# Two cross-attention layers with a quantised and a spiking feed-forward block

A Trainium2 kernel in raw Bass, and a series of changes to it. Each change is traced through the code, then its result is given.

For each layer, `fold_weights` turns the value or the output weights and folds the two, transposes the first context groups, splits them into a high and a low part (`Chi`, `Clo`) and re-tiles them into `Vhi` and `Vlo`. `attention` then makes keys and values, takes the softmax over 77 keys and adds the result to `X` over 64 batches, with rings such as `ST` and `V` between the engines. `quantised_ffn` follows layer 0 and `spiking_ffn` follows layer 1. Each phase is a block with one stream per engine: semaphores order work inside a block, and the engines meet between blocks. Layer 0's attention semaphores are listed in `p["spent"]`, and `quantised_ffn` clears that range before layer 1 uses the numbers again.

## The inputs

The reference program's inputs, by name, type and shape:

~~~text
x: float32 [64, 128, 128]
ctx_1024: float32 [64, 77, 128]
mask_BxS2_bf1: bool [64, 77]
g_xattn: float32 [2]
g_ffn: float32 [2]
L0_xattn_Wq: float32 [128, 1024]
L0_xattn_Wk: float32 [128, 1024]
L0_xattn_Wv: float32 [128, 1024]
L0_xattn_Wo: float32 [1024, 128]
L0_xattn_bo: float32 [128]
L0_ffn_W_in: float32 [128, 512]
L0_ffn_b_in: float32 [512]
L0_ffn_W_out: float32 [512, 128]
L0_ffn_b_out: float32 [128]
L1_xattn_Wq: float32 [1024, 128]
L1_xattn_Wkv: float32 [2048, 128]
L1_xattn_Wout: float32 [128, 1024]
L1_xattn_b_out: float32 [128]
L1_ffn_W_fc: float32 [512, 128]
L1_ffn_W_proj: float32 [128, 512]
~~~

## The kernel

This version passes the check below. Parts that the changes do not touch are left out, as marked.

~~~python
from contextlib import ExitStack
import concourse.bass as bass
import concourse.mybir as mybir
F32 = mybir.dt.float32
F32R = mybir.dt.float32r
BF16 = mybir.dt.bfloat16
U8 = mybir.dt.uint8
ALU = mybir.AluOpType
ACT = mybir.ActivationFunctionType
X_AXIS = mybir.AxisListType.X
BATCH, QUERIES, KEYS, CH = 64, 128, 77, 128
HEADS, HEAD_DIM, FF = 16, 64, 512
INNER = HEADS * HEAD_DIM
GROUP = 4
GROUPS = BATCH // GROUP
PAIR = 2 * GROUP
HK = HEADS * KEYS
CHUNKS = -(-HK // 128)
LAST = HK - 128 * (CHUNKS - 1)
KEYCOLS = GROUP * KEYS
KEYPAD = KEYS + 1
UNITS = [(0, 6), (6, 12), (12, 16)]
BANKS3 = [(0, 4), (4, 8), (8, CHUNKS)]
TILE_KEYS = 16
TILES = -(-KEYS // TILE_KEYS)
TAIL = KEYS - TILE_KEYS * (TILES - 1)
OCTET = PAIR * KEYS
QUARTERS = 4
BLOCKS = TILES * QUARTERS
PLAN = [3, 3, 3, 3, 3, 3, 2, 0]
RING = 6
VRING = 3
CTX = 4
FC = FF // 128
INNER_CHUNKS = INNER // 128
EPS = 1e-5
ROUND = 1.5 * 2.0 ** 23
MASKED = 2.0 ** 100
STEPS, BETA, THRESHOLD = 5, 0.9, 1.0
RANGE, SCALE = 4, 3
def wait(engine, sem, value):
    if not isinstance(value, int) or value > 0:
        engine.wait_ge(sem, value)
def settle(engine, p):
    engine.wait_ge(p["const"], 4)
def carry(nc, p):
    nc.vector.memset(p["tick"][:, :], 0.0)
def raw_weights(p, w):
    return {n: p["work"][:, INNER * i:INNER * (i + 1)] for i, n in enumerate("qkvo")}
# ... lines 50 to 61 left out
def context_buffers(nc, s, layer):
    c = {"C": s.enter_context(nc.sbuf_tensor(f"C_{layer}", [KEYPAD, CTX, GROUP, CH], F32)),
         "Chi": s.enter_context(nc.sbuf_tensor(f"Chi_{layer}", [128, CTX, KEYCOLS], F32R)),
         "Clo": s.enter_context(nc.sbuf_tensor(f"Clo_{layer}", [128, CTX, KEYCOLS], F32R)),
         "Vhi": s.enter_context(nc.sbuf_tensor(f"Vhi_{layer}", [128, 2, OCTET], F32R)),
         "Vlo": s.enter_context(nc.sbuf_tensor(f"Vlo_{layer}", [128, 2, OCTET], F32R))}
    c["c_in"] = [s.enter_context(nc.semaphore(f"c_in{i}_{layer}")) for i in range(CTX)]
    for n in ("ct_turned", "chi_out", "clo_out", "tiled"):
        c[n] = s.enter_context(nc.semaphore(f"{n}_{layer}"))
    return c
def load_context(sp, c, dram, g):
    sp.dma_start(c["C"][0:KEYS, g % CTX, :, :], dram[g * GROUP:(g + 1) * GROUP].rearrange("b k d -> k b d")
                 ).then_inc(c["c_in"][g % CTX], 16)
def turn_context(nc, p, c, bank, g):
    for b in range(GROUP):
        last = nc.tensor.transpose(bank[:, b * KEYPAD:(b + 1) * KEYPAD], c["C"][0:KEYPAD, g % CTX, b, :],
                                   p["ident"][0:KEYPAD, 0:KEYPAD])
    last.then_inc(c["ct_turned"], 1)
def by_key(x, width):
    return x[:, 0:GROUP * width].rearrange("p (b k) -> p b k", k=width)[:, :, 0:KEYS]
def context_hi(nc, c, bank, g):
    nc.scalar.activation(by_key(c["Chi"][:, g % CTX, :], KEYS), by_key(bank, KEYPAD), ACT.Copy).then_inc(c["chi_out"], 1)
def context_lo(nc, c, bank, g):
    nc.vector.tensor_tensor(by_key(c["Clo"][:, g % CTX, :], KEYS), by_key(bank, KEYPAD),
                            by_key(c["Chi"][:, g % CTX, :], KEYS).bitcast(F32), ALU.subtract).then_inc(c["clo_out"], 1)
def tile_context(nc, pool, c, g):
    pool.wait_ge(c["chi_out"], g + 1)
    pool.wait_ge(c["clo_out"], g + 1)
    side, first, split = (g // 2) % 2, GROUP * (g % 2), TILE_KEYS * (TILES - 1)
    for whole, tiled in ((c["Chi"], c["Vhi"]), (c["Clo"], c["Vlo"])):
        rows = by_key(whole[:, g % CTX, :], KEYS).bitcast(F32)
        body = tiled[:, side, 0:PAIR * split].rearrange("p (t b k) -> p t b k", b=PAIR, k=TILE_KEYS)
        nc.gpsimd.tensor_copy(body[:, :, first:first + GROUP, :],
                              rows[:, :, 0:split].rearrange("p b (t k) -> p t b k", k=TILE_KEYS)
                              ).then_inc(c["tiled"], 1)
        tail = tiled[:, side, PAIR * split:OCTET].rearrange("p (b k) -> p b k", k=TAIL)
        nc.gpsimd.tensor_copy(tail[:, first:first + GROUP, :], rows[:, :, split:KEYS]).then_inc(c["tiled"], 1)
def places(n, half, odd):
    return slice(8 * half + odd, 8 * half + 8, 2) if n == 0 else slice(2 * odd + half, HEADS, 4)
def fold_weights(nc, p, layer, w, loaded, ctx, ctx_dram):
    turn = "v" if "v" in w["turn"] else "o"
    with ExitStack() as tmp:
        raw = raw_weights(p, w)
        heads_first = tmp.enter_context(nc.sbuf_tensor(f"w_hd_{turn}{layer}", [128, INNER_CHUNKS, 128], F32))
        hd = {n: heads_first[:, :, :] if n == turn else raw[n].rearrange("p (j c) -> p j c", c=CH) for n in "vo"}
        gcol = tmp.enter_context(nc.sbuf_tensor(f"gcol{layer}", [128, 1], F32))
        borow = tmp.enter_context(nc.sbuf_tensor(f"borow{layer}", [128, CH], F32))
        banks = [tmp.enter_context(nc.psum_tensor(f"fold_bank{layer}_{i}", [128, 4, 128], F32)) for i in range(4)]
        turn_banks = [tmp.enter_context(nc.psum_tensor(f"turn_bank{layer}_{i}", [128, 4, 128], F32)) for i in range(2)]
        ctx_banks = [tmp.enter_context(nc.psum_tensor(f"ctx_bank{layer}_{i}", [128, 512], F32)) for i in range(2)]
        if layer == 1:
            m_in, bias_made = tmp.enter_context(nc.semaphore("m_in")), tmp.enter_context(nc.semaphore("bias_made"))
            M8 = tmp.enter_context(nc.sbuf_tensor("M8", [BATCH, KEYS], U8))
            MB = tmp.enter_context(nc.sbuf_tensor("MB", [BATCH, HEADS, KEYS], F32))
        sem = {n: tmp.enter_context(nc.semaphore(f"{n}_{layer}")) for n in
# ... lines 117 to 121 left out
        def _(sp):
            if layer == 0:
                load_weights(sp, p, w, loaded, "vo")
            else:
                sp.dma_start(M8[:, :], w["mask"].rearrange("o (b k) -> (o b) k", k=KEYS)).then_inc(m_in, 16)
            for g in range(CTX):
                sp.wait_ge(sem["padded"], g + 1)
                load_context(sp, ctx, ctx_dram, g)
                if layer == 0 and g == 1:
                    load_weights(sp, p, w, loaded, "qk")
            if layer == 0:
                load_x(sp, p, w, 0)
                load_x(sp, p, w, 1)
            else:
                sp.wait_ge(bias_made, 1)
                sp.dma_start(p["bias"], MB[:, :, :].rearrange("b h k -> b (h k)")).then_inc(p["bias_sent"], 16)
                sp.wait_ge(p["bias_sent"], 16)
        @block.gpsimd
        def _(pool):
            if layer == 0:
                nc.gpsimd.memset(p["ident"][:, :], 0.0).then_inc(p["const"], 1)
                nc.gpsimd.memset(p["identb"][:, :], 0.0).then_inc(p["const"], 1)
                nc.gpsimd.memset(p["half"][:, :], -0.5)
                nc.gpsimd.memset(p["ones"][:, :], 1.0)
                nc.gpsimd.memset(p["onesb"][:, :], 1.0)
                pool.wait_ge(p["const"], 2)
                for m in (p["ident"], p["identb"]):
                    nc.gpsimd.affine_select(out=m[:, :], in_=m[:, :], compare_op=ALU.not_equal, fill=1.0, base=0,
                                            pattern=[[-1, 128]], channel_multiplier=1).then_inc(p["const"], 1)
            for g in range(2):
                tile_context(nc, pool, ctx, g)
        @block.tensor
        def _(pe):
            pe.wait_ge(p["const"], 4)
            pe.wait_ge(loaded[turn], 16)
            for half in range(2):
                for j in range(4):
                    c = 4 * half + j
                    last = nc.tensor.transpose(turn_banks[half][:, j, :], raw[turn][:, 128 * c:128 * c + 128],
                                               p["ident"][:, :])
                last.then_inc(sem["turned"], 1)
            for g in range(2):
                pe.wait_ge(ctx["c_in"][g], 16)
                turn_context(nc, p, ctx, ctx_banks[g], g)
            for n in "vo":
                pe.wait_ge(loaded[n], 16)
            pe.wait_ge(sem["turned_out"], 2)
            for half in range(2):
                for j in range(4):
                    for odd in range(2):
                        rows = slice(64 * odd, 64 * odd + 64)
                        last = nc.tensor.matmul(banks[2 * half + odd][:, j, :], hd["v"][rows, 4 * half + j, :],
                                                hd["o"][rows, 4 * half + j, :], start=True, stop=True)
                last.then_inc(sem["folded"], 1)
        @block.scalar
        def _(act):
            act.dma_start(gcol[:, :], w["gate"].partition_broadcast(128)).then_inc(sem["params_in"], 16)
            act.dma_start(borow[:, :], w["bias"].partition_broadcast(128)).then_inc(sem["params_in"], 16)
            for half in range(2):
                act.wait_ge(sem["turned"], half + 1)
                nc.scalar.activation(heads_first[:, 4 * half:4 * half + 4, :], turn_banks[half][:, :, :],
                                     ACT.Copy).then_inc(sem["turned_out"], 1)
            for g in range(2):
                act.wait_ge(ctx["ct_turned"], g + 1)
                context_hi(nc, ctx, ctx_banks[g], g)
            for half in range(2):
                act.wait_ge(sem["folded"], half + 1)
                for odd in range(2):
                    nc.scalar.activation(p["Bhi"][:, places(1, half, odd), :], banks[2 * half + odd][:, :, :],
                                         ACT.Copy).then_inc(sem["hi_done"], 1)
            act.wait_ge(sem["params_in"], 32)
            nc.scalar.activation(p["gate"][:, :], gcol[:, :], ACT.Tanh).then_inc(sem["gate_done"], 1)
        @block.vector
        def _(dve):
            for i in range(CTX):
                nc.vector.memset(ctx["C"][:, i, :, :], 0.0).then_inc(sem["padded"], 1)
            if layer == 1:
                dve.wait_ge(m_in, 16)
                nc.vector.tensor_scalar(MB[:, :, :], M8[:, :].unsqueeze(1).to_broadcast([BATCH, HEADS, KEYS]),
                                        MASKED, -MASKED, ALU.mult, ALU.add).then_inc(bias_made, 1)
            for g in range(2):
                dve.wait_ge(ctx["chi_out"], g + 1)
                context_lo(nc, ctx, ctx_banks[g], g)
            for half in range(2):
                for odd in range(2):
                    dve.wait_ge(sem["hi_done"], 2 * half + odd + 1)
                    heads = places(1, half, odd)
                    nc.vector.tensor_tensor(p["Blo"][:, heads, :], banks[2 * half + odd][:, :, :],
                                            p["Bhi"][:, heads, :].bitcast(F32), ALU.subtract).then_inc(sem["lo_done"], 1)
            dve.wait_ge(sem["gate_done"], 1)
            dve.wait_ge(sem["params_in"], 32)
            nc.vector.tensor_scalar(p["gbias"][:, :], borow[:, :], p["gate"][:, 0:1], None, ALU.mult)
def tile_rows(t):
    return 128 if t < TILES - 1 else PAIR * TAIL
def attention(nc, p, layer, ctx, ctx_dram, w, loaded, ffn=None):
    with ExitStack() as s:
        def sb(name, shape, dt=F32):
            return s.enter_context(nc.sbuf_tensor(f"{name}_{layer}", shape, dt))
        def ps(name, shape):
            return s.enter_context(nc.psum_tensor(f"{name}_{layer}", shape, F32))
        def sem(name):
            handle = s.enter_context(nc.semaphore(f"{name}_{layer}"))
            if layer == 0:
                p["spent"].append(handle.num)
            return handle
        Chi, Clo, Vhi, Vlo = ctx["Chi"], ctx["Clo"], ctx["Vhi"], ctx["Vlo"]
        G = sb("G", [128, 2, GROUP, HEADS, KEYS])
        ST = sb("ST", [128, RING, 512])
        V = [p["work"][:, TILES * 2 * CH * i:TILES * 2 * CH * (i + 1)].rearrange("p (t c) -> p t c", c=2 * CH)
             for i in range(VRING)]
        PT = sb("PT", [128, CHUNKS, QUERIES])
        E = [sb(f"E{i}", [128, HEADS, KEYS]) for i in range(2)]
        PN = [sb(f"PN{i}", [128, HK]) for i in range(2)]
        XN = sb("XN", [128, GROUP, CH])
        XT = sb("XT", [128, 2, GROUP, QUERIES])
        BN = sb("BN", [128, GROUP, 6])
        MV = sb("MV", [128, GROUP, 2])
        VE = sb("VE", [128, GROUP])
        RS = sb("RS", [128, GROUP])
        MX = sb("MX", [128, HEADS])
        SM = sb("SM", [128, HEADS])
        RC = sb("RC", [128, 2, HEADS])
# ... lines 244 to 249 left out
        raw = raw_weights(p, w)
        hd = {n: (E[i][:, :, :].rearrange("p h k -> p (h k)")[:, 0:INNER] if layer == 0 else raw[n]
                  ).rearrange("p (j c) -> p j c", c=CH) for i, n in enumerate("qk")}
        live = CH if layer == 0 else CH - 1
        c_in, ct_turned, chi_out, clo_out, tiled = (ctx[n] for n in ("c_in", "ct_turned", "chi_out", "clo_out", "tiled"))
        if layer == 1:
            bias_in, one_done = [sem("bias_in0"), sem("bias_in1")], sem("one_done")
        score_ready, max_done, shifted, exp_done = sem("score_ready"), sem("max_done"), sem("shifted"), sem("exp_done")
        sum_done, recip_done, prob_ready = sem("sum_done"), sem("recip_done"), sem("prob_ready")
        made, made_out, first_made = sem("made"), sem("made_out"), sem("first_made")
        first_out = [sem("first_out0"), sem("first_out1")]
        sent = [sem(f"sent{i}") for i in range(RING)]
        v_in = [sem(f"v_in{i}") for i in range(VRING)]
        p_turned, p_out = sem("p_turned"), sem("p_out")
        out_ready, x_done, xb_done = sem("out_ready"), sem("x_done"), sem("xb_done")
        bn_done, mv_done, ve_done, rs_done, xn_done = sem("bn_done"), sem("mv_done"), sem("ve_done"), sem("rs_done"), sem("xn_done")
        xt_turned, xt_out = sem("xt_turned"), sem("xt_out")
        bn2_done, mv2_done, ve2_done = sem("bn2_done"), sem("mv2_done"), sem("ve2_done")
        w_turned, w_turned_out, folded = sem("w_turned"), sem("w_turned_out"), sem("folded_a")
        ahi_out, alo_out = sem("ahi_out"), sem("alo_out")
        if layer == 0:
            WT, WQ = sb("WT", [128, FC, 128]), sb("WQ", [128, FC, 128], BF16)
            AM, SC = sb("AM", [128, 2, FC]), sb("SC", [128, 2, FC])
# ... lines 273 to 277 left out
        FIRST = BLOCKS + HEADS
        SCALED, ROUNDED = 4, 5
        OCTETS = BATCH // PAIR
        def products(t):
            keys = [("key", (t % GROUP) * 4 + j) for j in range(4)] if t // GROUP + 1 < GROUPS else []
            octet, n = t // PAIR + 1, t % PAIR
            start = octet * BLOCKS + sum(PLAN[:n])
            values = [("value", start + j) for j in range(PLAN[n])] if octet < OCTETS else []
            out = []
            for j in range(4):
                out += keys[j:j + 1] + values[j:j + 1]
            return out
        MADE = [0]
        for t in range(BATCH):
            MADE.append(MADE[-1] + len(products(t)))
        def sends(n, i):
            return sum(1 for v in range(n) if v % RING == i)
        @block.sync
        def _(sp):
            def send(v):
                octet, t, q = v // BLOCKS, v % BLOCKS // QUARTERS, v % QUARTERS
                rows = tile_rows(t)
                sp.dma_start(p["values"][octet % 2, t, 2 * q:2 * q + 2, 0:rows, :].rearrange("h p c -> p h c"),
                             ST[0:rows, v % RING, :].rearrange("p (h c) -> p h c", c=2 * CH)).then_inc(sent[v % RING], 16)
            def fetch(t):
                octet, b = t // PAIR, t % PAIR
                if b == 0:
                    for i in range(RING):
                        sp.wait_ge(sent[i], 16 * sends((octet + 1) * BLOCKS, i))
                wait(sp, out_ready, t - VRING + 1)
                for n in range(TILES):
                    keys = TILE_KEYS if n < TILES - 1 else TAIL
                    sp.dma_start(V[t % VRING][0:8 * keys, n, :], p["values"][octet % 2, n, :, b * keys:(b + 1) * keys, :]
# ... lines 311 to 326 left out
            for t in range(BATCH):
# ... lines 328 to 333 left out
                if t % GROUP == 0 and group + CTX < GROUPS:
                    sp.wait_ge(ct_turned, group + 1)
                    load_context(sp, ctx, ctx_dram, group + CTX)
                if layer == 1 and t % GROUP == 1 and 1 <= group < GROUPS - 1:
                    sp.wait_ge(score_ready, group * 3 * GROUP)
                    place_bias(group + 1)
                if t % PAIR == 0 and t // PAIR >= 1:
                    for back in range(VRING):
                        last = t - 1 - back
                        sp.wait_ge(v_in[last % VRING], 16 * TILES * (last // VRING + 1))
                for kind, v in products(t):
                    n += 1
# ... lines 346 to 351 left out
        def _(pe):
# ... lines 353 to 381 left out
            def fold(half):
                if layer == 0:
                    pe.wait_ge(w_turned_out, 4)
                else:
                    pe.wait_ge(loaded["k"], 16)
                    pe.wait_ge(centred, 1)
                for j in range(4):
                    for odd in range(2):
                        rows = slice(64 * odd, 64 * odd + 64)
                        last = nc.tensor.matmul(fold_banks[half][odd][:, j, :], hd["k"][rows, 4 * half + j, :],
                                                hd["q"][rows, 4 * half + j, :], start=True, stop=True)
                last.then_inc(folded, 1)
            def later_context(g):
                pe.wait_ge(alo_out, 2)
                pe.wait_ge(c_in[g], 16)
                turn_context(nc, p, ctx, pT[g - 2][:, :, :].rearrange("p j c -> p (j c)"), g)
            pe.wait_ge(tiled, 8)
            for n in range(BLOCKS):
                wait(pe, first_out[n % 2], n // 2 - 1)
                make_values(first_banks[n % 4], n).then_inc(first_made, 1)
                if layer == 0 and n in (4, 6, 8, 10):
                    turn_weight("q" if n < 8 else "k", n // 2 % 2)
                if n == 13:
                    fold(0)
                if n == 15:
                    fold(1)
                if n == 18:
                    later_context(2)
                    later_context(3)
# ... lines 411 to 419 left out
            def slot(t):
# ... lines 421 to 424 left out
                def produce(j):
                    if j < len(todo):
# ... lines 427 to 434 left out
                        else:
                            if t % PAIR == 0:
                                pe.wait_ge(tiled, 8 * (which // BLOCKS + 1))
                            make_values(pP[m % 2], which).then_inc(made, 1)
                def scores(u):
# ... lines 440 to 455 left out
                def turn_probs(n):
# ... lines 457 to 459 left out
                    if n < 2:
                        wait(pe, p_out, (t - 1) * 3 + n - 1 if n else (t - 1) * 3)
                    else:
                        pe.wait_ge(p_out, (t - 1) * 3 + 1)
# ... lines 464 to 469 left out
                def weigh(n):
# ... lines 471 to 473 left out
                    if n == 0:
                        wait(pe, x_done, t - 1)
                        pe.wait_ge(v_in[(t - 1) % VRING], 16 * TILES * ((t - 1) // VRING + 1))
                    pe.wait_ge(p_out, (t - 1) * 3 + n + 1)
                    for c in range(c0, c1):
# ... lines 479 to 492 left out
                if b == 3 and cur and group + CTX < GROUPS:
                    wait(pe, x_done, t - 1)
                    pe.wait_ge(c_in[group % CTX], 16 * (group // CTX + 2))
                    turn_context(nc, p, ctx, pO, group + CTX)
                if layer == 0 and t == 5:
# ... lines 498 to 538 left out
        def _(act):
# ... lines 540 to 553 left out
            def fold_hi(half):
                act.wait_ge(folded, half + 1)
                for odd in range(2):
                    nc.scalar.activation(p["Ahi"][:, places(0, half, odd), :], fold_banks[half][odd], ACT.Copy,
                                         scale=HEAD_DIM ** -0.5).then_inc(ahi_out, 1)
            for n in range(0, BLOCKS, 2):
                act.wait_ge(first_made, n + 1)
# ... lines 561 to 567 left out
            for g in range(2, CTX):
                act.wait_ge(ct_turned, g + 1)
                context_hi(nc, ctx, pT[g - 2][:, :, :].rearrange("p j c -> p (j c)"), g)
            x_out(0)
# ... lines 572 to 574 left out
            def slot(t):
# ... lines 576 to 611 left out
                if b == 3 and cur and group + CTX < GROUPS:
                    act.wait_ge(ct_turned, group + CTX + 1)
                    act.wait_ge(tiled, 4 * (group + 1))
                    context_hi(nc, ctx, pO, group + CTX)
                if layer == 0 and t == 5:
# ... lines 617 to 640 left out
        def _(dve):
# ... lines 642 to 706 left out
            def largest_weights():
# ... lines 708 to 712 left out
                dve.wait_ge(f_step, 1)
                nc.vector.tensor_scalar(AM[:, :, :], AM[:, :, :], 1e-8, None, ALU.max).then_inc(f_step, 1)
                dve.wait_ge(f_step, 2)
                nc.vector.reciprocal(SC[:, :, :], AM[:, :, :]).then_inc(f_step, 1)
# ... lines 717 to 728 left out
            def scale_weights():
                WOUT, inv = ffn["WOUT"], ffn["inv"]
                for c in range(FC):
                    nc.vector.tensor_scalar(WOUT[:, c, :], WOUT[:, c, :], ROUND, inv[:, 1, c:c + 1],
                                            ALU.subtract, ALU.mult)
            def slot(t):
# ... lines 735 to 737 left out
                def row_max(u):
                    if cur:
                        h0, h1 = UNITS[u]
                        dve.wait_ge(score_ready, t * 3 + u + 1)
                        nc.vector.tensor_reduce(MX[:, h0:h1],
                                                pS[u][:, 0:(h1 - h0) * KEYS].rearrange("p (h k) -> p h k", k=KEYS),
                                                X_AXIS, ALU.max).then_inc(max_done, 1)
                def shift(u):
                    if cur:
# ... lines 747 to 778 left out
                if cur:
                    dve.wait_ge(exp_done, (t + 1) * 3)
                    nc.vector.tensor_reduce(SM[:, :], E[t % 2][:, :, :], X_AXIS, ALU.add).then_inc(sum_done, 1)
                    dve.wait_ge(sum_done, t + 1)
                    nc.vector.reciprocal(RC[:, t % 2, :], SM[:, :]).then_inc(recip_done, 1)
                else:
                    residual(BATCH - 1)
                    dve.wait_ge(x_done, BATCH)
                    statistics_after(GROUPS - 1)
            for t in range(BATCH + 1):
                slot(t)
                if layer == 0 and t == 7:
                    largest_weights()
                if layer == 0 and t == 11:
                    round_weights()
                if layer == 0 and t == 15:
                    scale_weights()
        @block.gpsimd
        def _(pool):
            def inverse_deviation(g):
                pool.wait_ge(ve_done, g + 1)
                wait(pool, xn_done, g)
                nc.gpsimd.tensor_tensor(RS[:, :], VE[:, :], p["half"][:, 0:GROUP], ALU.pow).then_inc(rs_done, 1)
            def add_bias(g):
                pool.wait_ge(xn_done, g + 1)
                rows = p["X"][:, g * GROUP:(g + 1) * GROUP, :]
                nc.gpsimd.tensor_tensor(rows, rows, p["gbias"][:, :].unsqueeze(1).to_broadcast([128, GROUP, CH]),
                                        ALU.add).then_inc(xb_done, 1)
            def normalise(t, n):
                k0, k1 = ((0, 32), (32, 64), (64, KEYS))[n]
                e = E[t % 2][:, :, k0:k1]
                out = PN[t % 2][:, HEADS * k0:HEADS * k1]
                if n < 2:
                    e = e.rearrange("p h (t k) -> p t h k", k=TILE_KEYS)
                    out = out.rearrange("p (t h k) -> p t h k", h=HEADS, k=TILE_KEYS)
                    scale = RC[:, t % 2, :].unsqueeze(1).unsqueeze(3).to_broadcast([128, 2, HEADS, TILE_KEYS])
                else:
                    out = out.rearrange("p (h k) -> p h k", k=TAIL)
                    scale = RC[:, t % 2, :].unsqueeze(2).to_broadcast([128, HEADS, TAIL])
                nc.gpsimd.tensor_tensor(out, e, scale, ALU.mult).then_inc(prob_ready, 1)
            def deviation_after(g):
                rows = slice(g * GROUP, (g + 1) * GROUP)
                pool.wait_ge(ve2_done, g + 1)
                nc.gpsimd.tensor_tensor(p["rs"][:, rows], p["rs"][:, rows], p["half"][:, 0:GROUP], ALU.pow)
            if layer == 1:
                pool.wait_ge(loaded["q"], 16)
                body = hd["q"][:, :, 0:CH - 1]
                nc.gpsimd.tensor_tensor(body, body, hd["q"][:, :, CH - 1:CH].to_broadcast([128, INNER_CHUNKS, CH - 1]),
# ... lines 827 to 831 left out
            for t in range(BATCH):
# ... lines 833 to 838 left out
                if b == 3 and group + CTX < GROUPS:
                    later = (group + CTX) // 2
                    wait(pool, made, MADE[PAIR * (later - 2)])
                    tile_context(nc, pool, ctx, group + CTX)
                pool.wait_ge(recip_done, t + 1)
                wait(pool, p_turned, (t - 1) * 3)
                for n in range(3):
                    normalise(t, n)
# ... lines 847 to 849 left out
def quantised_ffn(nc, p, w, next_w, next_loaded, spiking):
    with ExitStack() as s:
        def sb(name, shape, dt=F32):
            return s.enter_context(nc.sbuf_tensor(name, shape, dt))
        def sem(name):
            return s.enter_context(nc.semaphore("f0_" + name))
        HID = sb("HID", [128, GROUPS, FC, 512])
        HALVES = sb("HALVES", [128, 2, FC * 512])
# ... lines 858 to 871 left out
        amax = sb("amax", [128, GROUPS - 1 + FC])
        def half_of(i, first, n):
            return HALVES[:, i, 512 * first:512 * (first + n)]
        XN = [half_of(0, i, 1).rearrange("p (b d) -> p b d", d=CH) for i in range(2)]
        XQ = [half_of(0, 2 + i, 1).rearrange("p (b d) -> p b d", d=CH) for i in range(2)]
        HI = [half_of(1, i, 1).bitcast(BF16)[:, 0:512] for i in range(2)]
        LO = [half_of(1, i, 1).bitcast(BF16)[:, 512:1024] for i in range(2)]
        raw_fc = half_of(1, 2, 1).rearrange("p (c d) -> p c d", d=CH)
        raw_proj = half_of(1, 3, 1)
        HQ = [HALVES[:, i, :].rearrange("p (c n) -> p c n", c=FC) for i in range(2)]
        pX = [s.enter_context(nc.psum_tensor(f"u_px{i}", [128, 512], F32)) for i in range(2)]
        pU = [s.enter_context(nc.psum_tensor(f"u_pu{i}", [128, 512], F32)) for i in range(FC)]
        pF = s.enter_context(nc.psum_tensor("pF", [128, 512], F32))
        pP = s.enter_context(nc.psum_tensor("pP", [128, 512], F32))
# ... lines 886 to 895 left out
        def _(sp):
            sp.dma_start(gcol[:, :], w["gate"].partition_broadcast(128)).then_inc(gate_in, 16)
            sp.dma_start(brow[:, :], w["b_out"].partition_broadcast(128)).then_inc(bias_in, 16)
            with nc.allow_non_contiguous_dma("512 bias values, once"):
                sp.dma_start(b_in[:, :], w["b_in"].rearrange("(c p) -> p c", p=128)).then_inc(up_bias_in, 16)
            sp.dma_start(raw_fc, spiking["W_fc"].rearrange("(c p) d -> p c d", p=128)).then_inc(raw_in, 16)
            sp.dma_start(raw_proj, spiking["W_proj"]).then_inc(raw_in, 16)
            load_weights(sp, p, next_w, next_loaded, "ovqk")
        @block.gpsimd
        def _(pool):
            def normalise(g):
                half, rows = g % 2, slice(g * GROUP, (g + 1) * GROUP)
                if g >= 2:
                    pool.wait_ge(xq_ready, g - 1)
                nc.gpsimd.tensor_tensor(XN[half], p["X"][:, rows, :], p["mv"][:, rows, 0:1].to_broadcast([128, GROUP, CH]),
                                        ALU.subtract).then_inc(centred, 1)
                pool.wait_ge(centred, g + 1)
                nc.gpsimd.tensor_tensor(XN[half], XN[half], p["rs"][:, rows].unsqueeze(2).to_broadcast([128, GROUP, CH]),
                                        ALU.mult).then_inc(xn_ready, 1)
            nc.gpsimd.sem_clear(range(min(p["spent"]), max(p["spent"]) + 1))
            for g in range(GROUPS):
                normalise(g)
            pool.wait_ge(gbias_made, 1)
            for g in range(GROUPS):
                rows = p["X"][:, g * GROUP:(g + 1) * GROUP, :]
                nc.gpsimd.tensor_tensor(rows, rows, gbias[:, :].unsqueeze(1).to_broadcast([128, GROUP, CH]),
                                        ALU.add).then_inc(biased, 1)
        @block.tensor
        def _(pe):
            def across(n):
                nc.tensor.matmul(pX[0][:, 0:128], peak[:, n:n + 1].to_broadcast([128, 128]), p["ident"][:, :],
                                 start=True, stop=True).then_inc(spread, 1)
            def turn(g):
                pe.wait_ge(xq_ready, g + 1)
                for b in range(GROUP):
                    last = nc.tensor.transpose(pX[g % 2][:, 128 * b:128 * b + 128], XQ[g % 2][:, b, :], p["ident"][:, :])
                last.then_inc(xq_turned, 1)
            pe.wait_ge(step_, RANGE)
            across(0)
            turn(0)
            for g in range(GROUPS):
                if g + 1 < GROUPS:
                    turn(g + 1)
                pe.wait_ge(hi_out, g + 1)
                pe.wait_ge(lo_out, g + 1)
                for c in range(FC):
                    wait(pe, gelu_done, g * FC + c - FC + 1)
                    f = slice(128 * c, 128 * c + 128)
                    nc.tensor.matmul(pU[c][:, :], WIN[:, f], HI[g % 2], start=True, stop=False)
                    nc.tensor.matmul(pU[c][:, :], WIN[:, f], LO[g % 2], start=False, stop=True).then_inc(up_ready, 1)
                if g == 1:
                    pe.wait_ge(raw_in, 32)
                    for c in range(FC):
                        n = slice(128 * c, 128 * c + 128)
                        nc.tensor.transpose(pF[:, n], raw_fc[:, c, :], p["ident"][:, :])
                        last = nc.tensor.transpose(pP[:, n], raw_proj[:, n], p["ident"][:, :])
                    last.then_inc(raw_turned, 1)
            pe.wait_ge(step_, RANGE + SCALE + 1)
            across(1)
            for g in range(GROUPS):
                if g >= 2:
                    pe.wait_ge(x_done, g - 1)
                if g >= 1:
                    pe.wait_ge(hq_ready, GROUP + g)
                for b in range(GROUP):
                    if g == 0:
                        pe.wait_ge(hq_ready, b + 1)
                    n = slice(128 * b, 128 * b + 128)
                    for c in range(FC):
                        last = nc.tensor.matmul(pD[g % 2][:, n], HQ[g % 2][:, c, n], WOUT[:, c, :],
                                                start=c == 0, stop=c == FC - 1)
                last.then_inc(down_ready, 1)
        @block.scalar
        def _(act):
            def high(g):
                act.wait_ge(xq_turned, g + 1)
                if g >= 2:
                    act.wait_ge(up_ready, (g - 1) * FC)
                nc.scalar.activation(HI[g % 2], pX[g % 2][:, :], ACT.Copy, bias=-ROUND).then_inc(hi_out, 1)
            act.wait_ge(gate_in, 16)
            nc.scalar.activation(gate[:, :], gcol[:, :], ACT.Tanh).then_inc(tanh, 1)
            nc.scalar.activation(warm[:, :], gcol[:, :], ACT.Gelu)
            high(0)
            act.wait_ge(up_bias_in, 16)
            act.wait_ge(scaled, 1)
            for g in range(GROUPS):
                if g + 1 < GROUPS:
                    high(g + 1)
                for c in range(FC):
                    act.wait_ge(up_ready, g * FC + c + 1)
                    nc.scalar.activation(HID[:, g, c, :], pU[c][:, :], ACT.Gelu, bias=b_in[:, c:c + 1],
                                         scale=in_scale[:, c:c + 1]).then_inc(gelu_done, 1)
            act.wait_ge(raw_turned, 1)
            nc.scalar.activation(spiking["Fhi"][:, :], pF[:, :], ACT.Copy).then_inc(fhi_out, 1)
            nc.scalar.activation(spiking["WP"][:, :, :].rearrange("p c d -> p (c d)"), pP[:, :], ACT.Copy)
# ... lines 991 to 1074 left out
def spiking_ffn(nc, p, w, out_dram):
    with ExitStack() as s:
        def sb(name, shape, dt=F32):
            return s.enter_context(nc.sbuf_tensor("s_" + name, shape, dt))
        def ps(name, shape):
            return s.enter_context(nc.psum_tensor("s_" + name, shape, F32))
        def sem(name):
            return s.enter_context(nc.semaphore("s_" + name))
        Fhi, Flo, WP = w["Fhi"], w["Flo"], w["WP"]
        gcol, gate = sb("gcol", [128, 1]), sb("gate", [128, 1])
        XC = sb("XC", [128, GROUP, CH])
        XN = sb("XN", [128, GROUP, CH])
        Xhi = [sb(f"Xhi{i}", [128, 512], F32R) for i in range(2)]
        Xlo = [sb(f"Xlo{i}", [128, 512], F32R) for i in range(2)]
        R = [sb(f"R{i}", [128, FC, 512]) for i in range(2)]
        R2 = [sb(f"R2{i}", [128, FC, 512]) for i in range(2)]
        Y = [sb(f"Y{i}", [128, 512]) for i in range(2)]
        LEAK = [sb(f"LEAK{i}", [128, 512]) for i in range(2)]
        MEM = [sb(f"MEM{i}", [128, 512]) for i in range(2)]
        SPK = sb("SPK", [128, 2, STEPS, 512], BF16)
        O = [sb(f"O{i}", [128, GROUP, CH]) for i in range(2)]
# ... lines 1096 to 1108 left out
        LATER = STEPS - 1
        AHEAD = 4
        LOOPED = (GROUPS - AHEAD) // 2
# ... lines 1112 to 1123 left out
        def _(sp):
            sp.dma_start(gcol[:, :], w["gate"].partition_broadcast(128)).then_inc(in_gate, 16)
            def step(g, half, i):
                settle(sp, p)
                sp.wait_ge(o_ready, g + 1)
                sp.dma_start(out_dram[bass.ds(g * GROUP, GROUP)].rearrange("b q d -> q b d"),
                             O[half][:, :, :]).then_inc(stored[half], 16)
            run(sp, step)
            for half in range(2):
                sp.wait_ge(stored[half], 16 * (GROUPS // 2))
# ... lines 1134 to 1186 left out
        def _(act):
            def x_hi(g, half):
                act.wait_ge(xt_turned, g + 1)
                if has(g, -2):
                    act.wait_ge(up_ready, (g - 1) * FC)
                nc.scalar.activation(Xhi[half][:, :], pX[:, :], ACT.Copy).then_inc(xhi_out, 1)
            def hidden(g, half):
                for c in range(FC + 1):
                    if c < FC:
                        act.wait_ge(up_ready, g * FC + (c + 1))
                        if c == 0 and has(g, -2):
                            act.wait_ge(square_done, (g - 1) * FC)
                        nc.scalar.activation(R[half][:, c, :], pU[c][:, :], ACT.Relu).then_inc(relu_done, 1)
                    if c > 0:
                        act.wait_ge(relu_done, g * FC + c)
                        if c == 1 and has(g, -2):
                            act.wait_ge(y_ready, g - 1)
                        nc.scalar.activation(R2[half][:, c - 1, :], R[half][:, c - 1, :],
                                             ACT.Square).then_inc(square_done, 1)
            x_hi(0, 0)
            x_hi(1, 1)
            hidden(0, 0)
            x_hi(2, 0)
            hidden(1, 1)
            act.wait_ge(in_gate, 16)
            nc.scalar.activation(gate[:, :], gcol[:, :], ACT.Tanh).then_inc(tanh, 1)
            def step(g, half, i):
                act.wait_ge(y_ready, g + 1)
                if has(g, -2):
                    act.wait_ge(spiked[half], i * STEPS + (1 - STEPS))
                    act.wait_ge(leaked[half], i * LATER + (1 - LATER))
                nc.scalar.activation(Y[half][:, :], pY[half][:, :], ACT.Copy).then_inc(y_out, 1)
                if has(g, 2):
                    hidden(g + 2, half)
                if has(g, 3):
                    x_hi(g + 3, 1 - half)
            run(act, step)
# ... lines 1224 to 1278 left out
        @block.gpsimd
        def _(pool):
            def centre(g):
                wait(pool, xn_done, g)
                nc.gpsimd.tensor_tensor(XC[:, :, :], p["X"][:, bass.ds(g * GROUP, GROUP), :],
                                        p["mv"][:, bass.ds(g * GROUP, GROUP), 0:1].to_broadcast([128, GROUP, CH]),
                                        ALU.subtract).then_inc(xc_done, 1)
            def normalise(g):
                pool.wait_ge(xc_done, g + 1)
                wait(pool, xt_turned, g)
                nc.gpsimd.tensor_tensor(XN[:, :, :], XC[:, :, :],
                                        p["rs"][:, bass.ds(g * GROUP, GROUP)].unsqueeze(2).to_broadcast([128, GROUP, CH]),
                                        ALU.mult).then_inc(xn_done, 1)
            def reset(g, half, i, k):
                pool.wait_ge(leaked[half], i * LATER + (k + 1))
                pool.wait_ge(spiked[half], i * STEPS + (k + 1))
                nc.gpsimd.tensor_tensor(MEM[half][:, :], LEAK[half][:, :], SPK[:, half, k, :],
                                        ALU.subtract).then_inc(mem_done[half], 1)
            for g in range(4):
                centre(g)
                normalise(g)
            def step(g, half, i):
                before = i if half else i + (-1)
                reset(g, half, i, 0)
                if has(g, -1):
                    reset(g + (-1), 1 - half, before, 3)
                reset(g, half, i, 1)
                if has(g, 4):
                    centre(g + 4)
                reset(g, half, i, 2)
                if has(g, 4):
                    normalise(g + 4)
            run(pool, step)
            reset(GROUPS - 1, 1, GROUPS // 2 - 1, 3)
def program(nc, a, out):
    with ExitStack() as s:
        def sb(name, shape, dt=F32):
            return s.enter_context(nc.sbuf_tensor(name, shape, dt))
        p = {
# ... lines 1318 to 1321 left out
            "x_in": [s.enter_context(nc.semaphore(f"x_in{c}")) for c in range(4)],
            "stored": [s.enter_context(nc.semaphore(f"stored{i}")) for i in range(2)],
            "const": s.enter_context(nc.semaphore("const")),
# ... lines 1325 to 1331 left out
        loaded = [{n: s.enter_context(nc.semaphore(f"w_{n}_{layer}")) for n in "qkvo"} for layer in range(2)]
        p["spent"] = []
        p["bias"] = nc.dram_tensor("bias", (BATCH, HK), F32, kind="Internal").ap()
        p["bias_sent"] = s.enter_context(nc.semaphore("bias_sent"))
        p["values"] = nc.dram_tensor("values", (2, TILES, HEADS // 2, 128, 2 * CH), F32, kind="Internal").ap()
        def folded(layer, ffn=None):
            with ExitStack() as f:
                for n in ("Ahi", "Alo", "Bhi", "Blo"):
                    p[n] = f.enter_context(nc.sbuf_tensor(f"{n}{layer}", [128, HEADS, 128], F32R))
# ... lines 1341 to 1346 left out
        with ExitStack() as f:
            ffn = {"W_in": a["L0_ffn_W_in"], "b_in": a["L0_ffn_b_in"], "W_out": a["L0_ffn_W_out"],
                   "b_out": a["L0_ffn_b_out"], "gate": a["g_ffn"][0:1],
                   "WIN": f.enter_context(nc.sbuf_tensor("WIN", [128, FF], BF16)),
                   "WOUT": f.enter_context(nc.sbuf_tensor("WOUT", [128, FC, CH], F32)),
                   "inv": f.enter_context(nc.sbuf_tensor("inv", [128, 2, FC], F32))}
# ... lines 1353 to 1356 left out
def kernel(**inputs):
# ... lines 1358 to 1363 left out
    for name, value in inputs.items():
# ... lines 1365 to 1368 left out
        aps[name] = nc.dram_tensor(f"in_{name}", v.shape, _mybir.dt.from_np(v.dtype), kind="ExternalInput").ap()
    out = nc.dram_tensor("out_0", (BATCH, QUERIES, CH), _mybir.dt.float32, kind="ExternalOutput").ap()
# ... lines 1371 to 1374 left out
~~~

## The check

Each version is built for the chip and then run in the instruction-level simulator with its race detector on. The run must end, and the outputs must be finite and agree with the reference within bounds. A version can fail by a data race (a PSUM bank conflict among them), a semaphore race, a deadlock, NaN or inf, wrong values, a read of memory that it has not written, or a refusal by the build. The simulator fills memory that was never written with NaN and refuses most reads of bytes that still belong to an earlier tile.

## Change 1, to the kernel above

~~~diff
--- before.py
+++ after.py
@@ -795,6 +795,8 @@
                     scale_weights()
         @block.gpsimd
         def _(pool):
+            if layer == 1:
+                nc.gpsimd.sem_clear(range(min(p["spent"]), max(p["spent"]) + 1))
             def inverse_deviation(g):
                 pool.wait_ge(ve_done, g + 1)
                 wait(pool, xn_done, g)
@@ -912,7 +914,6 @@
                 pool.wait_ge(centred, g + 1)
                 nc.gpsimd.tensor_tensor(XN[half], XN[half], p["rs"][:, rows].unsqueeze(2).to_broadcast([128, GROUP, CH]),
                                         ALU.mult).then_inc(xn_ready, 1)
-            nc.gpsimd.sem_clear(range(min(p["spent"]), max(p["spent"]) + 1))
             for g in range(GROUPS):
                 normalise(g)
             pool.wait_ge(gbias_made, 1)
~~~

The `sem_clear` over the range of `p["spent"]` moves from the pool block of `quantised_ffn` to the start of the layer 1 pool block in `attention`. Two things are to be checked: whether no other engine can wait on or increment a semaphore of that range before the clear runs, and whether the range holds no count of `ctx` or `loaded` that layer 1 still needs.

`attention` records each layer 0 handle with `p["spent"].append(handle.num)`. The stack `s` gives the numbers back when layer 0 ends, with layer 0's counts still in them, and layer 1 draws on them again. The old clear ran in an earlier block than that use. The new one is Pool's first instruction inside the block that uses them, and four other streams start beside it.

The tensor engine meets `pe.wait_ge(centred, 1)` in `fold(0)`, at `n == 13`. Its printed waits before that are `tiled` 8, counted in `fold_weights`, then `first_out` and `loaded["k"]`; no printed line has Pool count either of these after the clear. Where `centred`, or another semaphore of layer 1, holds a number of the range, a wait can therefore pass on layer 0's count before the clear zeroes it; with `centred` the matmuls then read `hd["q"]` while Pool is still rewriting it.

`loaded` is drawn in `program` and stays held; the kernel above clears this range while SP fills `next_loaded`. Layer 1's `ctx` counts arise in `fold_weights`, now before the clear, but the unordered wait on `centred` already breaks the move.

Verdict: it fails with a semaphore race.

Result: the version failed with a semaphore race.

~~~text
SemaphoreRace: PE (I-12014) waits for semaphore $177 centred_1 >= 1 but is not ordered after Pool (I-20134) (cleared it to 0), which can make it false again: on hardware the wait may pass before that, after it, or never.
~~~

## Change 2, to the kernel above

~~~diff
--- before.py
+++ after.py
@@ -256,6 +256,7 @@
             bias_in, one_done = [sem("bias_in0"), sem("bias_in1")], sem("one_done")
         score_ready, max_done, shifted, exp_done = sem("score_ready"), sem("max_done"), sem("shifted"), sem("exp_done")
         sum_done, recip_done, prob_ready = sem("sum_done"), sem("recip_done"), sem("prob_ready")
+        last_ready = sem("last_ready")
         made, made_out, first_made = sem("made"), sem("made_out"), sem("first_made")
         first_out = [sem("first_out0"), sem("first_out1")]
         sent = [sem(f"sent{i}") for i in range(RING)]
@@ -290,6 +291,18 @@
         MADE = [0]
         for t in range(BATCH):
             MADE.append(MADE[-1] + len(products(t)))
+        def probabilities(t, n):
+            k0, k1 = ((0, 32), (32, 64), (64, KEYS))[n]
+            e = E[t % 2][:, :, k0:k1]
+            out = PN[t % 2][:, HEADS * k0:HEADS * k1]
+            if n < 2:
+                e = e.rearrange("p h (t k) -> p t h k", k=TILE_KEYS)
+                out = out.rearrange("p (t h k) -> p t h k", h=HEADS, k=TILE_KEYS)
+                scale = RC[:, t % 2, :].unsqueeze(1).unsqueeze(3).to_broadcast([128, 2, HEADS, TILE_KEYS])
+            else:
+                out = out.rearrange("p (h k) -> p h k", k=TAIL)
+                scale = RC[:, t % 2, :].unsqueeze(2).to_broadcast([128, HEADS, TAIL])
+            return out, e, scale
         def sends(n, i):
             return sum(1 for v in range(n) if v % RING == i)
         @block.sync
@@ -395,9 +408,11 @@
                 pe.wait_ge(alo_out, 2)
                 pe.wait_ge(c_in[g], 16)
                 turn_context(nc, p, ctx, pT[g - 2][:, :, :].rearrange("p j c -> p (j c)"), g)
-            pe.wait_ge(tiled, 8)
+            pe.wait_ge(tiled, 4)
             for n in range(BLOCKS):
                 wait(pe, first_out[n % 2], n // 2 - 1)
+                if n == QUARTERS * (TILES - 1):
+                    pe.wait_ge(tiled, 8)
                 make_values(first_banks[n % 4], n).then_inc(first_made, 1)
                 if layer == 0 and n in (4, 6, 8, 10):
                     turn_weight("q" if n < 8 else "k", n // 2 % 2)
~~~

The tensor engine's wait for `tiled` 8 before the first blocks becomes 4, with 8 awaited at the last tile; an uncalled `probabilities` and an unused `last_ready` are added. Two things are to be checked: whether `tiled` at 4 covers every copy into `Vhi` and `Vlo` that the earlier blocks read, and whether the `p["spent"]` range with `last_ready` holds no live semaphore at `sem_clear`.

One `tile_context` call makes four copies, body and tail into `Vhi`, then body and tail into `Vlo`, each adding 1 to `tiled`. A full tile is 128 columns, `b=PAIR` batches of 16 keys, and `first:first + GROUP` gives group 0 the first four batches and group 1 the rest. Count 4 marks group 0 alone, while blocks 0 to 15 span both groups. The block boundary covers the rest: both calls stand in Pool's stream of `fold_weights`, and the engines meet before `attention` starts. The kernel already relies on that meeting: DVE's writes to `p["Blo"]` outlive `fold_weights`, but their only count, `sem["lo_done"]`, is drawn from `tmp` and given back with it, so `attention` cannot wait for it. So `tiled` is 8 when the loop begins, and both the wait for 4 and the one at `n == 16` are met.

`last_ready` is drawn by the same `sem`, so at layer 0 its number joins `p["spent"]`. No line increments or awaits it. Semaphores that are still live from earlier, such as `loaded`, were held when layer 0's run was drawn. Those of `quantised_ffn` are drawn after it, and the kernel above already clears the range while they count, which would race if they lay inside it. One more number drawn inside that run adds no live count. `probabilities` emits nothing.

Verdict: it passes the check.

Result: the version passed the check.

## Change 3, to the kernel above

~~~diff
--- before.py
+++ after.py
@@ -173,6 +173,9 @@
                         last = nc.tensor.matmul(banks[2 * half + odd][:, j, :], hd["v"][rows, 4 * half + j, :],
                                                 hd["o"][rows, 4 * half + j, :], start=True, stop=True)
                 last.then_inc(sem["folded"], 1)
+            for g in range(2):
+                pe.wait_ge(ctx["c_in"][g], 16)
+                turn_context(nc, p, ctx, ctx_banks[g], g)
         @block.scalar
         def _(act):
             act.dma_start(gcol[:, :], w["gate"].partition_broadcast(128)).then_inc(sem["params_in"], 16)
@@ -181,9 +184,6 @@
                 act.wait_ge(sem["turned"], half + 1)
                 nc.scalar.activation(heads_first[:, 4 * half:4 * half + 4, :], turn_banks[half][:, :, :],
                                      ACT.Copy).then_inc(sem["turned_out"], 1)
-            for g in range(2):
-                act.wait_ge(ctx["ct_turned"], g + 1)
-                context_hi(nc, ctx, ctx_banks[g], g)
             for half in range(2):
                 act.wait_ge(sem["folded"], half + 1)
                 for odd in range(2):
~~~

In `fold_weights` the tensor engine gains a second `turn_context` loop over groups 0 and 1 after the fold matmuls, and the scalar engine loses its `context_hi` loop. Two things are to be checked: whether `chi_out` still reaches the counts that `context_lo` and `tile_context` await, and whether each later wait on `ct_turned` still stands for the group it names.

`context_hi` holds the only increment of `chi_out`, one per group. For groups 0 and 1 it was called from the loop that the scalar engine loses; the added tensor engine loop raises only `ct_turned`. In `fold_weights`, DVE stops at `dve.wait_ge(ctx["chi_out"], g + 1)` with g = 0, needing 1 and seeing 0. Pool stops at `pool.wait_ge(c["chi_out"], g + 1)` in `tile_context`, also at 0 against 1.

The scalar engine's remaining waits, `turned`, `folded` and `params_in`, need from these two engines only `const` and `padded`, which both count before they stop, so it reaches the end of its block and waits there for Pool and DVE. The next `context_hi` stands in `attention`, behind that meeting. Pool and DVE wait for the scalar engine's increment, and the scalar engine waits for them to leave the block: a deadlock.

`ct_turned` is also wrong. Two loops of two groups bring it to 4, so `act.wait_ge(ct_turned, g + 1)` for g = 2 and 3 in `attention` would pass before `later_context` turns those groups. That fault is never met, since no engine enters `attention`.

Verdict: it deadlocks.

Result: the version deadlocked.

~~~text
DeadlockException: Deadlock detected!
simulate(): machine quiescent with 11 timeline(s) still parked — deadlock:
  Core 0: ACT waits for PL, PL waits for ACT.
  The program has branches, so an instruction said to be still to come may never run.
  Core 0: ACT is stuck at I-186 (EventSemaphore, just before kernel.py:550): barrier_Pool_Activation_PE_DVE_SP_release (Sem97) is 0 and must be >= 1. PL I-195 (EventSemaphore, just before kernel.py:801) would add 4, but comes 13 instructions after I-81, where PL is stuck; 5 more instructions would add to it.
  Core 0: PL is stuck at I-81 (EventSemaphore, just before kernel.py:94): chi_out_0 (Sem121) is 0 and must be >= 1. ACT I-5537 (Activation, kernel.py:83) would add 1, but comes 27 instructions after I-186, where ACT is stuck; 13 more instructions would add to it.
[cut]
~~~
